# A change to a kernel

A Trainium2 kernel in Tile for eight cores. Each change is traced through the code before it is run; then its result is given, and at the end why.

## The inputs

From the reference program:

~~~python
kernel_name = 'mk_conv_preact_d2_conv_nchw512_8a238e'
~~~

The reference program's inputs, by name, type and shape, before any split over the cores:

~~~text
x: bfloat16 [8, 512, 32, 32]
L0_conv_cv1_w: bfloat16 [512, 512, 1, 1]
L0_conv_cv1_bn: bfloat16 [4, 512]
L0_conv_cv2_w: bfloat16 [512, 1024, 1, 1]
L0_conv_cv2_bn: bfloat16 [4, 512]
L0_conv_m_cv1_w: bfloat16 [2, 256, 256, 3, 3]
L0_conv_m_cv1_bn: bfloat16 [2, 4, 256]
L0_conv_m_qkv_w: bfloat16 [2, 768, 256, 1, 1]
L0_conv_m_rw: bfloat16 [2, 1, 4, 64, 1, 32]
L0_conv_m_rh: bfloat16 [2, 1, 4, 64, 32, 1]
L0_conv_m_cv2_w: bfloat16 [2, 256, 256, 1, 1]
L0_conv_m_cv2_bn: bfloat16 [2, 4, 256]
L1_conv_conv: bfloat16 [512, 512, 1, 1]
L1_conv_S: bfloat16 [512, 16]
L1_conv_T: bfloat16 [512, 16]
~~~

## The kernel

This version passes the check below. Parts that the changes do not touch are left out, as marked.

~~~python
import functools
from contextlib import ExitStack
from concourse import mybir
from concourse.libnrt import (
    PhysicalAddress,
    get_dma_mask_from_physical,
    logical_to_physical_core_id,
)
BF = mybir.dt.bfloat16
F32 = mybir.dt.float32
ALU = mybir.AluOpType
ACTF = mybir.ActivationFunctionType
# ... lines 13 to 18 stand in the diff
        "L0_conv_m_cv1_w": ("hbm", "core_a", "core_b", None, None),
        "L0_conv_m_qkv_w": ("hbm", "core_a", "core_b", None, None),
        "L0_conv_m_cv2_w": ("hbm", "core_a", "core_b", None, None),
        "L0_conv_cv2_w": (None, ("core_a", "core_b", "hbm"), None, None),
        "L1_conv_conv": (None, ("core_a", "core_b"), None, None),
        "L1_conv_S": (("core_a", "core_b"), None),
    }
@functools.cache
def _to_rank0(node_id_4):
    phys = [logical_to_physical_core_id(lg, node_id_4, trn_type="TRN2") for lg in range(128)]
    plan = {}
    for lg, ps in enumerate(phys):
        r = lg % 8
        pd = phys[lg - r]
        plan[ps] = (r, pd, get_dma_mask_from_physical(ps, pd) if r else 0)
    return tuple(plan[p] for p in range(128))
def kernel(tc, ins, outs):
    with ExitStack() as es:
        _Kernel(tc, ins, outs[0], es).run()
class _Kernel:
    def __init__(self, tc, ins, out, es):
        self.tc, self.nc, self.ins, self.out, self.es = tc, tc.nc, ins, out, es
        nc = self.nc
        self.pe, self.act, self.dve, self.pool, self.sp = nc.tensor, nc.scalar, nc.vector, nc.gpsimd, nc.sync
        self.cst = es.enter_context(tc.sbuf_pool(name="cst", bufs=1))
        self.ovp = es.enter_context(tc.sbuf_pool(name="ovp", bufs=1))
        self.ov_at = 0
        self.wrk = es.enter_context(tc.sbuf_pool(name="wrk", bufs=2))
        self.psS = es.enter_context(tc.psum_pool(name="psS", bufs=2))
        self.psA = es.enter_context(tc.psum_pool(name="psA", bufs=1))
        self.psM = es.enter_context(tc.psum_pool(name="psM", bufs=2))
    def ct(self, shape, dt, name, tag=None):
        return self.cst.tile(shape, dt, name=name, tag=tag or name)
    def ov(self, shape, dt, name):
        t = self.ovp.tile(shape, dt, name=name, offset=self.ov_at)
        n = mybir.dt.size(dt)
        for d in shape[1:]:
            n *= d
        self.ov_at += (n + 31) // 32 * 32
        return t
    def wt(self, shape, dt, name, **k):
        return self.wrk.tile(shape, dt, name=name, tag=k.pop("tag", name), **k)
    def loads(self):
        ct, ins, sp, act = self.ct, self.ins, self.sp, self.act
        self.x = [ct([128, 1024], BF, f"x{c}") for c in range(4)]
        xin = ins["x"][0].rearrange("(c p) h w -> c p (h w)", p=128)
        self.bnr = self.ov([64, 128], BF, "bnr")
        self.w1n = self.ov([128, 4, 512], BF, "w1n")
        self.mw1n = self.ov([128, 1152], BF, "mw1n")
        self.qkvn = self.ov([128, 3, 128], BF, "qkvn")
        self.mw2n = self.ov([128, 128], BF, "mw2n")
        self.w2n = self.ov([128, 4, 128], BF, "w2n")
        self.wLn = self.ov([128, 4, 128], BF, "wLn")
        self.rwt = ct([128, 2, 2, 32], BF, "rwt")
        self.rht = ct([128, 2, 2, 32], BF, "rht")
        self.stt = self.ov([128, 5, 16], BF, "stt")
        pool = self.pool
        def ld(c):
            sp.dma_start(out=self.x[c][:], in_=xin[c])
        ld(0)
        ld(3)
        ld(1)
        sp.dma_start(out=self.mw1n[:], in_=ins["L0_conv_m_cv1_w"][0].rearrange("p i a b -> p (i a b)"))
        ld(2)
        sp.dma_start(out=self.w1n[:], in_=ins["L0_conv_cv1_w"].rearrange("(t p) i a b -> p t (i a b)", p=128))
        pool.dma_start(out=self.bnr[0:16], in_=ins["L0_conv_cv1_bn"].rearrange("a (t p) -> (a t) p", p=128))
        pool.dma_start(out=self.bnr[16:32], in_=ins["L0_conv_cv2_bn"].rearrange("a (t p) -> (a t) p", p=128))
        pool.dma_start(out=self.bnr[32:48], in_=ins["L0_conv_m_cv1_bn"].rearrange("n a (t p) -> (n a t) p", p=128))
        pool.dma_start(out=self.bnr[48:64], in_=ins["L0_conv_m_cv2_bn"].rearrange("n a (t p) -> (n a t) p", p=128))
        sp.dma_start(out=self.qkvn[:], in_=ins["L0_conv_m_qkv_w"][0].rearrange("(t p) i a b -> p t (i a b)", p=128))
        sp.dma_start(out=self.mw2n[:], in_=ins["L0_conv_m_cv2_w"][0].rearrange("p i a b -> p (i a b)"))
        for n in range(2):
            sp.dma_start(out=self.rwt[:, n], in_=ins["L0_conv_m_rw"][n, 0].rearrange("h d a f -> (h d) (a f)").rearrange("(t p) f -> p t f", p=128))
            sp.dma_start(out=self.rht[:, n], in_=ins["L0_conv_m_rh"][n, 0].rearrange("h d f a -> (h d) (f a)").rearrange("(t p) f -> p t f", p=128))
        sp.dma_start(out=self.stt[:, 0], in_=ins["L1_conv_S"][:, :])
        sp.dma_start(out=self.stt[:, 1:5], in_=ins["L1_conv_T"].rearrange("(t p) g -> p t g", p=128))
        sp.dma_start(out=self.wLn[:], in_=ins["L1_conv_conv"].rearrange("(t p) i a b -> p t (i a b)", p=128))
        sp.dma_start(out=self.w2n[:], in_=ins["L0_conv_cv2_w"].rearrange("(t p) i a b -> p t (i a b)", p=128))
    def constants(self):
        ct, pool, dve = self.ct, self.pool, self.dve
        self.identf = ct([128, 128], F32, "identf")
        self.ident = ct([128, 128], BF, "ident")
        pool.memset(self.identf[:], 1.0)
        pool.affine_select(out=self.identf[:], in_=self.identf[:], pattern=[[-1, 128]], base=0,
                           channel_multiplier=1, compare_op=ALU.is_equal, fill=0.0)
        pool.tensor_copy(self.ident[:], self.identf[:])
        self.gavg = ct([128, 128], F32, "gavg")
        pool.memset(self.gavg[:], 1.0 / 16.0)
        gv = self.gavg[:].rearrange("p (g s) -> p g s", s=16)
        pool.affine_select(out=gv, in_=gv, pattern=[[-16, 8], [0, 16]], base=0, channel_multiplier=1,
                           compare_op=ALU.is_ge, fill=0.0)
        pool.affine_select(out=gv, in_=gv, pattern=[[16, 8], [0, 16]], base=15, channel_multiplier=-1,
                           compare_op=ALU.is_ge, fill=0.0)
        self.onesf = ct([128, 128], F32, "onesf")
        pool.memset(self.onesf[:], 1.0)
        self.onesb = ct([128, 128], BF, "onesb")
        pool.memset(self.onesb[:], 1.0)
        self.warm = ct([128, 512], BF, "warm")
        pool.memset(self.warm[:], 0.0)
    def constants2(self):
        ct, pool = self.ct, self.pool
        self.yp = [[ct([128, 34, 34], BF, f"yp{n}{k}") for k in range(2)] for n in range(3)]
        for n in range(3):
            for k in range(2):
                self.border(self.yp[n][k])
        self.v = ct([128, 8, 4, 65], BF, "v")
        pool.memset(self.v[:, :, :, 64:65], 1.0)
        self.iota = self.ov([128, 512], F32, "l_iota")
        pool.iota(self.iota[:], pattern=[[1, 512]], base=0, channel_multiplier=0, allow_small_or_imprecise_dtypes=True)
        self.own = ct([128, 4], F32, "l_own")
        pool.iota(self.own[:], pattern=[[128, 4]], base=0, channel_multiplier=1, allow_small_or_imprecise_dtypes=True)
    def border(self, y):
# ... lines 131 to 139 stand in the diff
            for p in range(2):
                self.pool.tensor_tensor(self.rsum[n][:, p].rearrange("q (a b) -> q a b", b=32),
                                        self.rht[:, n, p, :].unsqueeze(2).to_broadcast([128, 32, 32]),
                                        self.rwt[:, n, p, :].unsqueeze(1).to_broadcast([128, 32, 32]), op=ALU.add)
    def bn_prep(self):
        ct, pe, dve, act = self.ct, self.pe, self.dve, self.act
        bnT = self.psM.tile([128, 64], BF, name="bnT", tag="m")
        pe.transpose(bnT[:], self.bnr[:], self.ident[0:64, 0:64])
        bn = ct([128, 64], F32, "bn")
        dve.tensor_copy(bn[:], bnT[:])
        self.bns = ct([128, 16], F32, "bns")
        self.bnb = ct([128, 16], F32, "bnb")
        self.hs = ct([128, 16], F32, "hs")
        self.hb = ct([128, 16], F32, "hb")
        var = ct([128, 16], F32, "bnv")
        bns, bnb = self.bns, self.bnb
        a = bn[:, 0:32].rearrange("p (s a t) -> p s a t", s=2, a=4)
        b = bn[:, 32:64].rearrange("p (s a t) -> p s a t", s=4, a=4)
        def v4(t):
            return t[:, 0:8].rearrange("p (s t) -> p s t", s=2), t[:, 8:16].rearrange("p (s t) -> p s t", s=4)
        va, vb = v4(var)
        dve.tensor_scalar_add(va, a[:, :, 3], 0.001)
        dve.tensor_scalar_add(vb, b[:, :, 3], 0.001)
        act.activation(var[:], var[:], ACTF.Sqrt)
        if True:
            dve.reciprocal(var[:], var[:])
            for src, (vv, ss, bb) in ((a, [v4(t)[0] for t in (var, bns, bnb)]), (b, [v4(t)[1] for t in (var, bns, bnb)])):
                dve.tensor_mul(ss, src[:, :, 0], vv)
                dve.tensor_mul(bb, src[:, :, 2], ss)
                dve.tensor_sub(bb, src[:, :, 1], bb)
            dve.tensor_scalar_mul(self.hs[:], bns[:], 0.5)
            dve.tensor_scalar_mul(self.hb[:], bnb[:], 0.5)
    def gn_coef(self, mom, k, name):
        dve, wt = self.dve, self.wt
        gp = self.psM.tile([128, k, 2], F32, name=f"gp{name}", tag="m")
        self.pe.matmul(gp[:].rearrange("p a b -> p (a b)"), lhsT=self.gavg[:], rhs=mom[:].rearrange("p a b -> p (a b)"),
                       start=True, stop=True)
        g = wt([128, k, 2], F32, f"g{name}")
        dve.tensor_copy(g[:], gp[:])
        v = wt([128, k], F32, f"v{name}")
        dve.tensor_mul(v[:], g[:, :, 0], g[:, :, 0])
        dve.tensor_sub(v[:], g[:, :, 1], v[:])
        dve.tensor_scalar(v[:], v[:], 0.0, 1e-5, op0=ALU.max, op1=ALU.add)
        self.act.activation(v[:], v[:], ACTF.Sqrt)
        rstd = wt([128, k], F32, f"rs{name}")
        dve.reciprocal(rstd[:], v[:])
        nb = wt([128, k], F32, f"nb{name}")
        dve.scalar_tensor_tensor(nb[:], g[:, :, 0], -1.0, rstd[:], op0=ALU.mult, op1=ALU.mult)
        return rstd, nb
    def gn1(self):
        dve, act, wt = self.dve, self.act, self.wt
        mv = wt([128, 4, 2], F32, "mv1")
        scr = wt([128, 1024], BF, "scr1", bufs=1)
        sq = wt([128, 2], F32, "sq1")
        act.activation(scr[:], self.x[3][:], ACTF.Square, accum_out=sq[:, 1:2])
        act.activation(scr[:], self.x[3][:], ACTF.Identity, accum_out=sq[:, 0:1])
        for c in range(3):
            st = wt([128, 2, 6], F32, f"st{c}")
            for h in range(2):
                dve.bn_stats(st[:, h], self.x[c][:, h * 512:(h + 1) * 512])
            dve.bn_aggr(mv[:, c], st[:].rearrange("p a b -> p (a b)"))
        m2 = wt([128, 3], F32, "m21")
# ... lines 202 to 207 left out
        self.share(0, self.g1, self.sh1)
        self.transposes([self.w1n[:, ot, it * 128:(it + 1) * 128] for it in range(4) for ot in range(4)],
                        self.w1T[:].rearrange("p a b o -> p (a b) o"), [dve])
        rs, nb = self.gn_coef(mv, 4, "n1")
        self.warm_up(6)
        self.xn = [self.ct([128, 1024], BF, f"xn{c}") for c in range(4)]
        for c in range(4):
            if c == 3:
                act.activation(self.xn[c][:], self.x[c][:], ACTF.Identity, scale=rs[:, c:c + 1], bias=nb[:, c:c + 1])
            else:
                dve.tensor_scalar(self.xn[c][:], self.x[c][:], rs[:, c:c + 1], nb[:, c:c + 1], op0=ALU.mult, op1=ALU.add)
    def transposes(self, blocks, dst, engs):
        for n, s in enumerate(range(0, len(blocks), 8)):
            b = blocks[s:s + 8]
            pt = self.psM.tile([128, 8, 128], BF, name="pt", tag="m")
            for k, ap in enumerate(b):
                self.pe.transpose(pt[:, k], ap, self.ident[:])
            e = engs[n % len(engs)]
            (self.act.copy if e is self.act else e.tensor_copy)(dst[:, s:s + len(b)], pt[:, 0:len(b)])
    def share(self, k, dst, src):
        cc = self.cc
        inc = cc.remote_dma_broadcast_einops(dst[:], src[:], remote_sem=cc.sems[k], repeat="R p f -> S p R f")
        cc.wait_inc(cc.sems[k], inc, acquire=[dst[:]])
    def l1_prep(self):
        ct, dve, act, pe, wt = self.ct, self.dve, self.act, self.pe, self.wt
        iota, own = self.iota, self.own
        stt = self.stt
        mx = ct([128, 5], F32, "l_mx")
        dve.tensor_reduce(mx[:], stt[:], axis=AX.X, op=ALU.max)
        e = ct([128, 5, 16], F32, "l_e")
        dve.tensor_tensor(e[:], stt[:], mx[:].unsqueeze(2).to_broadcast([128, 5, 16]), op=ALU.subtract)
        act.activation(e[:], e[:], ACTF.Exp)
        yield
        sm = ct([128, 5], F32, "l_sm")
        em = ct([128, 5], F32, "l_em")
        dve.tensor_reduce(sm[:], e[:], axis=AX.X, op=ALU.add)
        dve.tensor_reduce(em[:], e[:], axis=AX.X, op=ALU.max)
        gain = ct([128, 5], F32, "l_gain")
        dve.reciprocal(gain[:], sm[:])
        dve.tensor_mul(gain[:], gain[:], em[:])
        eq = ct([128, 5, 16], F32, "l_eq")
        dve.tensor_tensor(eq[:], e[:], em[:].unsqueeze(2).to_broadcast([128, 5, 16]), op=ALU.is_equal)
        dve.scalar_tensor_tensor(eq[:], eq[:], -1024.0, iota[:, 0:16].unsqueeze(1).to_broadcast([128, 5, 16]),
                                 op0=ALU.mult, op1=ALU.add)
        idx = ct([128, 5], F32, "l_idx")
        dve.tensor_reduce(idx[:], eq[:], axis=AX.X, op=ALU.min)
        dve.tensor_scalar_add(idx[:], idx[:], 1024.0)
        def row_bcast(cols, nt, dt, idm, on, name):
            dg = wt([128, 4, 128], dt, "dg")
            for t in range(nt):
                dve.tensor_scalar_mul(dg[:, t], idm[:], cols[:, t:t + 1])
            yield
            ps = self.psM.tile([128, nt * 128], F32, name="prow", tag="m")
            for t in range(nt):
                pe.matmul(ps[:, t * 128:(t + 1) * 128], lhsT=on[:], rhs=dg[:, t], start=True, stop=True)
            r = self.ov([128, nt * 128], F32, f"l_row{name}")
            dve.tensor_copy(r[:], ps[:])
            return r
        srow = yield from row_bcast(idx[:, 0:1], 1, F32, self.identf, self.onesf, "s")
        trow = yield from row_bcast(idx[:, 1:5], 4, F32, self.identf, self.onesf, "t")
        dve.scalar_tensor_tensor(trow[:], trow[:], 512.0, iota[:], op0=ALU.mult, op1=ALU.add)
        key = ct([128, 4], F32, "l_key")
# ... lines 270 to 282 stand in the diff
        wm = self.ov([128, 4, 128], BF, "l_wm")
        pm = self.ov([128, 4, 512], BF, "l_pm")
        for t in range(4):
            dve.scalar_tensor_tensor(wm[:, t], srow[:], idx[:, 1 + t:2 + t], self.wLn[:, t], op0=ALU.is_equal, op1=ALU.mult)
            dve.tensor_scalar(pm[:, t], iota[:], rr[:, t:t + 1], gain[:, 1 + t:2 + t], op0=ALU.is_equal, op1=ALU.mult)
            yield
        ps = self.psM.tile([128, 512], F32, name="pwl", tag="m")
        for t in range(4):
            pe.matmul(ps[:], lhsT=wm[:, t], rhs=pm[:, t], start=(t == 0), stop=(t == 3))
        dve.tensor_scalar_mul(self.sh3[:, 512:1024], ps[:], gain[:, 0:1])
        self.share(2, self.g3, self.sh3)
    def mw1(self, n, it, k, mt):
        return self.g1[:, mt * 4 + it * 2 + n, k * 128:(k + 1) * 128]
    def qkv(self, n, it, ot):
        return self.g2[:, (ot // 3) * 4 + it * 2 + n, (ot % 3) * 128:(ot % 3 + 1) * 128]
    def mw2(self, n, it, mt):
        return self.g2[:, mt * 4 + it * 2 + n, 384:512]
    def w2(self, it, mt):
# ... lines 301 to 346 stand in the diff
                               start=(it == 0), stop=(it == 1))
            if wh == 0:
                self.dve.tensor_copy(self.q[:, p, sl], ps[:])
            else:
                self.dve.tensor_add(self.k[:, p, sl], ps[:], self.rsum[n][:, p, sl])
    def vv(self, n, jp):
        ps = self.psM.tile([128, 2, 4, 64], F32, name="pv", tag="m")
        for jj in range(2):
            jt = 2 * jp + jj
            for half in range(2):
                for it in range(2):
                    self.pe.matmul(ps[:, jj, 2 * half:2 * half + 2].rearrange("p a b -> p (a b)"),
# ... lines 359 to 477 stand in the diff
        self.g1 = self.ov([128, 8, 1152], BF, "g1")
        self.g2 = ct([128, 8, 512], BF, "g2")
        self.g3 = ct([128, 8, 1024], BF, "g3")
        self.sh1 = self.ov([128, 1152], BF, "sh1")
        self.sh2 = self.ov([128, 512], BF, "sh2")
        self.sh3 = self.ov([128, 1024], BF, "sh3")
        self.loads()
        with tc.collective(replica_groups=ALL, shared_outs=[self.g1[:], self.g2[:], self.g3[:]], sems=3) as cc:
            self.cc = cc
            with tc.manual_schedule(engines={ET.PE, ET.Activation, ET.DVE}):
                self.compute()
        self.gather()
# ... lines 490 to 502 stand in the diff
        self.constants2()
        for h in range(2):
            for ot in (2, 3):
                self.cv1(ot, h)
# ... lines 507 to 581 stand in the diff
                if c == 2:
                    act.activation(x1n[c][:, sl], x1[c][:, sl], ACTF.Identity, scale=rs[:, c:c + 1], bias=nb[:, c:c + 1])
                elif c == 3:
                    self.pool.tensor_scalar(x1n[c][:, sl], x1[c][:, sl], rs[:, c:c + 1], nb[:, c:c + 1], op0=ALU.mult, op1=ALU.add)
                else:
                    dve.tensor_scalar(x1n[c][:, sl], x1[c][:, sl], rs[:, c:c + 1], nb[:, c:c + 1], op0=ALU.mult, op1=ALU.add)
        self.fin = [ct([128, 1024], BF, f"fin{m}", tag=f"z{m // 2}{m % 2}") for m in range(4)]
        pl = []
        for mt in range(4):
            if mt < 2:
# ... lines 592 to 599 stand in the diff
            for h in range(2):
                sl = slice(h * 512, (h + 1) * 512)
# ... lines 602 to 622 stand in the diff
        with tc.collective(replica_groups=ALL, shared_outs=[recv[:]], sems=4) as cc:
            for arm in tc.SwitchCoreId([ET.Pool, ET.SP, ET.Activation], n=128 if same else 512):
                par = arm.node_id_4 & 1
                rank, pd, mask = _to_rank0(par)[arm.pa.phys]
                pa = PhysicalAddress.from_phys(pd)
                if rank == 0:
                    cc.wait_entry_barrier(synchronizes=[recv[:]])
                    for m in range(4):
                        sp.dma_start(out=ov[m, :, 0], in_=fin[m][:])
                    n_inc = sum(_to_rank0(par)[logical_to_physical_core_id(arm.logical % 128 + s, par, trn_type="TRN2")][2].bit_count()
                                for s in range(1, 8))
                    for m in range(4):
                        cc.wait_inc(cc.sems[m], n_inc, acquire=[recv[:, m]])
                        (sp if m % 2 else act).dma_start(out=ov[m, :, 1:8], in_=recv[:, m])
                else:
                    for m in range(4):
                        cc.remote_dma(recv[:, m, rank - 1], fin[m][:], remote_sem=cc.sems[m], pid=pa.pnc,
                                      routing_id=pa.rid, dma_engine_mask=mask)
~~~

## The check

Each version is built for the chip and then run in the instruction-level simulator with its race detector on. The run must end, and the outputs must be finite and agree with the reference within bounds. A version can fail by a data race, a semaphore race, a deadlock, NaN or inf, wrong values, a read of memory that it has not written, or a refusal by the build. The simulator fills memory that was never written with NaN and refuses most reads of bytes that still belong to an earlier tile. Tile gives a tile its slot at its first write; tiles of one tag take their slots in the order in which the code first writes them, while other ready work may be reordered; a deadlock over slots is found when the kernel is built. The race detector takes semaphore waits and drains, with what follows from them, as order. Queue order serves between TensorE's matmuls and transposes, except in the row-tile case below; on another engine it does not order a compute instruction's write after an earlier compute instruction's read, whatever the distance. It also counts as data races, when nothing orders them, two engines on one PSUM bank and 32-partition quadrant, reads included; two matmuls from different row tiles of one tiling mode into one bank and quadrant; and two Pool instructions in which different Q7 cores both read or both write the same 16 partitions, the cores being counted from each operand's start partition. A wait on an engine's compute instruction covers its earlier compute instructions. Most reads of SBUF or PSUM bytes last written under another tensor's name are refused, padding included.

## Change 1, to the kernel above

~~~diff
--- before.py
+++ after.py
@@ -13,6 +13,7 @@
 AX = mybir.AxisListType
 ET = mybir.EngineType
 ALL = [list(range(8))]
+ICR = [(0, 12), (12, 12), (24, 8)]
 def input_shard_spec():
     return {
         "x": (("core_a", "core_b", "hbm"), None, None, None),
@@ -131,9 +132,9 @@
         self.pool.memset(y[:, 0:34:33, :], 0.0)
         self.pool.memset(y[:, 1:33, 0:34:33], 0.0)
     def warm_up(self, n):
-        ps = self.psA.tile([128, 2, 512], F32, name="pwu", tag="a")
+        ps = self.psA.tile([128, 512], F32, name="pwu", tag="a0")
         for _ in range(n):
-            self.pe.matmul(ps[:, 0], lhsT=self.warm[:, 0:128], rhs=self.warm[:], start=True, stop=True)
+            self.pe.matmul(ps[:], lhsT=self.warm[:, 0:128], rhs=self.warm[:], start=True, stop=True)
     def rel_pos(self):
         self.rsum = [self.ct([128, 2, 1024], BF, f"rsum{n}") for n in range(2)]
         for n in range(2):
@@ -270,13 +271,13 @@
         dve.scalar_tensor_tensor(key[:], idx[:, 1:5], 512.0, own[:], op0=ALU.mult, op1=ALU.add)
         rk = ct([128, 4], F32, "l_rk")
         for t in range(4):
-            scr = wt([128, 512], F32, "l_scr", tag="th")
+            scr = wt([128, 512], F32, "l_scr", tag="th", bufs=3)
             dve.tensor_scalar(scr[:], trow[:], key[:, t:t + 1], 0.0, op0=ALU.is_lt, op1=ALU.add, accum_out=rk[:, t:t + 1])
             yield
         rrow = yield from row_bcast(rk, 4, F32, self.identf, self.onesf, "r")
         rr = ct([128, 4], F32, "l_rr")
         for t in range(4):
-            scr = wt([128, 512], F32, "l_scr2", tag="hh")
+            scr = wt([128, 512], F32, "l_scr2", tag="hh", bufs=3)
             dve.scalar_tensor_tensor(scr[:], iota[:], rk[:, t:t + 1], rrow[:], op0=ALU.is_equal, op1=ALU.mult,
                                      accum_out=rr[:, t:t + 1])
             yield
@@ -301,46 +302,45 @@
         return self.g3[:, it, mt * 128:(mt + 1) * 128]
     def wL(self, it, mt):
         return self.g3[:, 2 * it, 512 + mt * 128:512 + (mt + 1) * 128]
-    def th_silu(self, dst, ps, si):
-        w = ps.shape[-1]
-        th = self.wt([128, 512], F32, "th")
-        hh = self.wt([128, 512], F32, "hh")
+    def silu_steps(self, ps, w, si, done):
+        th = self.wt([128, 512], F32, "th", bufs=3)
+        hh = self.wt([128, 512], F32, "hh", bufs=3)
         self.dve.tensor_scalar(hh[:, 0:w], ps, self.hs[:, si:si + 1], self.hb[:, si:si + 1], op0=ALU.mult, op1=ALU.add)
+        yield
         self.act.activation(th[:, 0:w], hh[:, 0:w], ACTF.Tanh)
-        self.dve.scalar_tensor_tensor(dst, th[:, 0:w], 1.0, hh[:, 0:w], op0=ALU.add, op1=ALU.mult)
-    def silu(self, dst, ps, si, tanh):
-        if tanh:
-            self.th_silu(dst, ps, si)
-        else:
-            self.act.activation(dst, ps, ACTF.Silu, bias=self.bnb[:, si:si + 1], scale=self.bns[:, si:si + 1])
-    def cv1(self, ot, h, tanh=False):
+        yield
+        done(th[:, 0:w], hh[:, 0:w])
+    def silu(self, dst, ps, si):
+        self.act.activation(dst, ps, ACTF.Silu, bias=self.bnb[:, si:si + 1], scale=self.bns[:, si:si + 1])
+    def cv1(self, ot, h):
         ps = self.psM.tile([128, 512], F32, name="pc1", tag="m")
         for it in range(4):
             self.pe.matmul(ps[:], lhsT=self.w1T[:, it, ot], rhs=self.xn[it][:, h * 512:(h + 1) * 512],
                            start=(it == 0), stop=(it == 3))
         if ot >= 2:
-            self.act.activation(self.yp[0][ot - 2][:, 1 + 16 * h:17 + 16 * h, 1:33],
-                                ps[:].rearrange("p (a b) -> p a b", b=32), ACTF.Silu,
-                                bias=self.bnb[:, ot:ot + 1], scale=self.bns[:, ot:ot + 1])
+            self.silu(self.yp[0][ot - 2][:, 1 + 16 * h:17 + 16 * h, 1:33], ps[:].rearrange("p (a b) -> p a b", b=32), ot)
         else:
-            self.silu(self.t1[ot][:, h * 512:(h + 1) * 512], ps[:], ot, tanh)
+            self.silu(self.t1[ot][:, h * 512:(h + 1) * 512], ps[:], ot)
     def conv(self, n, mt, r0, nr, tanh):
         y = self.yp[n]
         box = {}
         def mm(it, k):
             if "ps" not in box:
                 box["ps"] = self.psM.tile([128, 512], F32, name="pcv", tag="m")
-            ps = box["ps"]
+            ps = box["ps"][:, 0:nr * 32]
             dy, dx = k // 3, k % 3
-            self.pe.matmul(ps[:, 0:nr * 32], lhsT=self.mw1(n, it, k, mt),
-                           rhs=y[it][:, r0 + dy:r0 + dy + nr, dx:dx + 32],
+            self.pe.matmul(ps, lhsT=self.mw1(n, it, k, mt), rhs=y[it][:, r0 + dy:r0 + dy + nr, dx:dx + 32],
                            start=(it == 0 and k == 0), stop=(it == 1 and k == 8))
             if it == 1 and k == 8:
-                self.silu(self.z[n][mt][:, r0 * 32:(r0 + nr) * 32], ps[:, 0:nr * 32], 8 + 2 * n + mt, tanh)
+                dst = self.z[n][mt][:, r0 * 32:(r0 + nr) * 32]
+                if not tanh:
+                    return self.silu(dst, ps, 8 + 2 * n + mt)
+                return self.silu_steps(ps, nr * 32, 8 + 2 * n + mt, lambda th, hh: self.dve.scalar_tensor_tensor(
+                    dst, th, 1.0, hh, op0=ALU.add, op1=ALU.mult))
         return [(nr * 32 / 1950, functools.partial(mm, it, k)) for it in range(2) for k in range(9)]
-    def qk(self, n, p, h):
+    def qk(self, n, p, h, which=(0, 1)):
         sl = slice(h * 512, (h + 1) * 512)
-        for wh in range(2):
+        for wh in which:
             ps = self.psM.tile([128, 512], F32, name="pqk", tag="m")
             for it in range(2):
                 self.pe.matmul(ps[:], lhsT=self.qkv(n, it, 2 * wh + p), rhs=self.z[n][it][:, sl],
@@ -359,119 +359,181 @@
                                    lhsT=self.z[n][it][:, jt * 128:(jt + 1) * 128], rhs=self.qkv(n, it, 4 + half),
                                    start=(it == 0), stop=(it == 1))
         self.dve.tensor_copy(self.v[:, 2 * jp:2 * jp + 2, :, 0:64], ps[:])
-    def cv2_rhs(self, it, h):
+    def cv2_rhs(self, it, c):
+        r0, nr = ICR[c]
         if it < 2:
-            return self.t1[it][:, h * 512:(h + 1) * 512]
-        return self.yp[(it - 2) // 2][it % 2][:, 1 + 16 * h:17 + 16 * h, 1:33]
-    def cv2_part(self, mt, h):
+            return self.t1[it][:, r0 * 32:(r0 + nr) * 32]
+        return self.yp[(it - 2) // 2][it % 2][:, 1 + r0:1 + r0 + nr, 1:33]
+    def cv2_mm(self, ps, mt, it, c):
+        self.pe.matmul(ps, lhsT=self.w2(it, mt), rhs=self.cv2_rhs(it, c), start=(it == 0), stop=(it == 7))
+    def cv2(self, mt, c):
         box = {}
+        w = ICR[c][1] * 32
         def mm(it):
             if it == 0:
                 box["ps"] = self.psM.tile([128, 512], F32, name="pc2", tag="m")
-            self.pe.matmul(box["ps"][:], lhsT=self.w2(it, mt), rhs=self.cv2_rhs(it, h), start=(it == 0), stop=(it == 5))
+            self.cv2_mm(box["ps"][:, 0:w], mt, it, c)
+            if it == 7:
+                return self.cv2_steps(box["ps"][:, 0:w], mt, c)
+        return [(w / 1950, functools.partial(mm, it)) for it in range(8)]
+    def cv2_part(self, mt, c):
+        box = {}
+        w = ICR[c][1] * 32
+        sl = slice(ICR[c][0] * 32, ICR[c][0] * 32 + w)
+        def mm(it):
+            if it == 0:
+                box["ps"] = self.psM.tile([128, 512], F32, name="pc2", tag="m")
+            self.pe.matmul(box["ps"][:, 0:w], lhsT=self.w2(it, mt), rhs=self.cv2_rhs(it, c), start=(it == 0), stop=(it == 5))
             if it == 5:
-                self.dve.tensor_copy(self.acc[mt][:, h * 512:(h + 1) * 512], box["ps"][:])
-        return [(0.263, functools.partial(mm, it)) for it in range(6)]
-    def cv2_fin(self, mt, h, tanh):
-        sl = slice(h * 512, (h + 1) * 512)
-        ps = self.psM.tile([128, 512], F32, name="pc3", tag="m")
-        for it in (6, 7):
-            self.pe.matmul(ps[:], lhsT=self.w2(it, mt), rhs=self.cv2_rhs(it, h), start=(it == 6), stop=(it == 7))
-        u = self.wt([128, 512], F32, "u")
-        self.dve.tensor_add(u[:], ps[:], self.acc[mt][:, sl])
-        sv = self.wt([128, 512], F32, "sv")
-        self.silu(sv[:], u[:], 4 + mt, tanh)
-        self.x1_stats(mt, h, sv)
-    def x1_stats(self, mt, h, sv, sq_dve=False):
-        sl = slice(h * 512, (h + 1) * 512)
-        x1 = self.acc[mt]
-        self.dve.scalar_tensor_tensor(x1[:, sl], sv[:], 1.0, self.x[mt][:, sl], op0=ALU.mult, op1=ALU.add,
-                                      accum_out=self.sums[:, mt, 0, h:h + 1])
+                self.dve.tensor_copy(self.x1[mt][:, sl], box["ps"][:, 0:w])
+        return [(w / 1950, functools.partial(mm, it)) for it in range(6)]
+    def cv2_fin(self, mt, c):
+        box = {}
+        w = ICR[c][1] * 32
+        sl = slice(ICR[c][0] * 32, ICR[c][0] * 32 + w)
+        def mm(it):
+            if it == 6:
+                box["ps"] = self.psM.tile([128, 512], F32, name="pc3", tag="m")
+            self.pe.matmul(box["ps"][:, 0:w], lhsT=self.w2(it, mt), rhs=self.cv2_rhs(it, c), start=(it == 6), stop=(it == 7))
+            if it == 7:
+                u = self.wt([128, 512], F32, "u")
+                self.dve.tensor_add(u[:, 0:w], box["ps"][:, 0:w], self.x1[mt][:, sl])
+                return self.cv2_steps(u[:, 0:w], mt, c)
+        return [(w / 1950, functools.partial(mm, it)) for it in (6, 7)]
+    def cv2_steps(self, ps, mt, c):
+        def done(th, hh):
+            sv = self.wt([128, 512], F32, "sv")
+            self.dve.scalar_tensor_tensor(sv[:, 0:ps.shape[-1]], th, 1.0, hh, op0=ALU.add, op1=ALU.mult)
+            self.x1_sum(mt, c, sv)
+        yield from self.silu_steps(ps, ps.shape[-1], 4 + mt, done)
+        yield
+        self.x1_sq(mt, c)
+    def x1_sum(self, mt, c, sv):
+        r0, nr = ICR[c]
+        sl = slice(r0 * 32, (r0 + nr) * 32)
+        self.dve.scalar_tensor_tensor(self.x1[mt][:, sl], sv[:, 0:nr * 32], 1.0, self.x[mt][:, sl], op0=ALU.mult,
+                                      op1=ALU.add, accum_out=self.sums[:, mt, 0, c:c + 1])
+    def x1_sq(self, mt, c, dve=False):
+        r0, nr = ICR[c]
+        x1 = self.x1[mt][:, r0 * 32:(r0 + nr) * 32]
         scr = self.wt([128, 512], BF, "sqs")
-        acc = self.sums[:, mt, 1, h:h + 1]
-        if sq_dve:
-            self.dve.scalar_tensor_tensor(scr[:], x1[:, sl], 1.0, x1[:, sl], op0=ALU.mult, op1=ALU.mult, accum_out=acc)
+        acc = self.sums[:, mt, 1, c:c + 1]
+        if dve:
+            self.dve.scalar_tensor_tensor(scr[:, 0:nr * 32], x1, 1.0, x1, op0=ALU.mult, op1=ALU.mult, accum_out=acc)
         else:
-            self.act.activation(scr[:], x1[:, sl], ACTF.Square, accum_out=acc)
-    def attention(self, n, pre, fill, plan):
+            self.act.activation(scr[:, 0:nr * 32], x1, ACTF.Square, accum_out=acc)
+    def advance(self):
+        for t in list(self.tasks):
+            if next(t, self) is self:
+                self.tasks.remove(t)
+    def spend(self, fill, us):
+        while fill and us > 0:
+            c, f = fill.pop(0)
+            g = f()
+            us -= c
+            if g is not None and next(g, self) is not self:
+                self.tasks.append(g)
+        return us
+    def drain(self, fill, gap=1.0):
+        while fill or self.tasks:
+            self.advance()
+            self.spend(fill, gap)
+    def attention(self, n, pre, fills):
         pe, act, dve = self.pe, self.act, self.dve
         q, k, v = self.q, self.k, self.v
-        steps = [(h, p, jt) for h in range(2) for p in range(2) for jt in range(8)]
-        ps_of, a_of = {}, {}
+        steps = [(c, p, jt) for c in range(3) for p in range(2) for jt in range(8)]
+        a_of = {}
         self.ao = {}
-        pav = {}
+        acc = {}
         def S(s):
-            h, p, jt = steps[s]
+            c, p, jt = steps[s]
+            r0, nr = ICR[c]
+            w = nr * 32
             ps = self.psS.tile([128, 2, 512], F32, name="pss", tag="s")
             for e in range(2):
-                pe.matmul(ps[:, e], lhsT=k[e * 64:(e + 1) * 64, p, jt * 128:(jt + 1) * 128],
-                          rhs=q[e * 64:(e + 1) * 64, p, h * 512:(h + 1) * 512], start=True, stop=True)
-            a = self.wt([128, 2, 512], BF, "a", bufs=4)
-            act.activation(a[:], ps[:], ACTF.Exp, scale=0.125)
+                pe.matmul(ps[:, e, 0:w], lhsT=k[e * 64:(e + 1) * 64, p, jt * 128:(jt + 1) * 128],
+                          rhs=q[e * 64:(e + 1) * 64, p, r0 * 32:r0 * 32 + w], start=True, stop=True)
+            a = self.wt([128, 2, 384], BF, "a", bufs=4)
+            act.activation(a[:, :, 0:w], ps[:, :, 0:w], ACTF.Exp, scale=0.125)
             a_of[s] = a
         def AV(s):
-            h, p, jt = steps[s]
+            c, p, jt = steps[s]
+            nb = ICR[c][1] // 4
             if jt == 0:
-                pav[0] = self.psA.tile([128, 2, 512], F32, name="pav", tag="a")
+                acc[0] = [self.psA.tile([128, 512], F32, name="pav", tag=f"a{l}") for l in range(2)]
             a = a_of.pop(s)
-            for ib in range(4):
+            for ib in range(nb):
                 for e in range(2):
-                    c0 = ((ib % 2) * 2 + e) * 65
-                    pe.matmul(pav[0][:, ib // 2, c0:c0 + 65], lhsT=a[:, e, ib * 128:(ib + 1) * 128],
-                              rhs=v[:, jt, 2 * p + e, :], start=(jt == 0 and ib % 2 == 0 and e == 0), stop=(jt == 7),
-                              skip_group_check=True)
+                    c0 = (ib * 2 + e) * 65
+                    for l in range(2):
+                        pe.matmul(acc[0][l][:, c0:c0 + 65], lhsT=a[l * 64:(l + 1) * 64, e, ib * 128:(ib + 1) * 128],
+                                  rhs=v[l * 64:(l + 1) * 64, jt, 2 * p + e, :], start=(jt == 0 and c0 == 0), stop=(jt == 7),
+                                  skip_group_check=True)
             if jt == 7:
+                w = nb * 130
                 if p == 0:
-                    self.ao[h] = self.wt([128, 4, 256], BF, "ao")
-                for bk in range(2):
-                    pv4 = pav[0][:, bk, 0:260].rearrange("p (a b) -> p a b", b=65)
-                    rc = self.wt([128, 4, 1], F32, "rc")
-                    dve.reciprocal(rc[:], pv4[:, :, 64:65])
-                    dve.tensor_mul(self.ao[h][:, 2 * bk:2 * bk + 2, p * 128:(p + 1) * 128].rearrange("p a (e d) -> p a e d", d=64),
-                                   pv4[:, :, 0:64].rearrange("p (a e) d -> p a e d", e=2),
-                                   rc[:].rearrange("p (a e) o -> p a e o", e=2).to_broadcast([128, 2, 2, 64]))
-        debt = 0.0
+                    self.ao[c] = self.wt([128, 3, 256], BF, "ao")
+                sm = self.wt([128, 390], F32, "av1")
+                dve.tensor_copy(sm[:, 0:w], acc[0][0][:, 0:w])
+                dve.tensor_add(sm[:, 0:w], sm[:, 0:w], acc[0][1][:, 0:w])
+                s3 = sm[:, 0:w].rearrange("p (a b) -> p a b", b=65)
+                rc = self.wt([128, 6, 1], F32, "rc")
+                dve.reciprocal(rc[:, 0:2 * nb], s3[:, :, 64:65])
+                dve.tensor_mul(self.ao[c][:, 0:nb, p * 128:(p + 1) * 128].rearrange("p a (e d) -> p a e d", d=64),
+                               s3[:, :, 0:64].rearrange("p (a e) d -> p a e d", e=2),
+                               rc[:, 0:2 * nb].rearrange("p (a e) o -> p a e o", e=2).to_broadcast([128, nb, 2, 64]))
         N = len(steps)
-        for f in pre.get(0, []):
-            f()
+        def ahead(s):
+            for f in pre.get(s, []):
+                g = f()
+                if g is not None:
+                    self.tasks.append(g)
+        ahead(0)
         S(0)
         for s in range(N):
-            for f in pre.get(s + 1, []):
-                f()
+            ahead(s + 1)
             if s + 1 < N:
                 S(s + 1)
             if s >= 1:
                 AV(s - 1)
-            debt += plan
-            while debt > 0 and fill:
-                c, f = fill.pop(0)
-                f()
-                debt -= c
+            self.advance()
+            for a, b, fill in fills:
+                if a <= s <= b and ((s - a) % 2 == 1 or s == b):
+                    self.spend(fill, 1e9 if s == b else sum(c for c, _ in fill) * 2 / (b - s + 2))
         AV(N - 1)
-    def epi_T(self, h):
+    def epi(self, n, c):
+        r0, nr = ICR[c]
+        w, nb = nr * 32, nr // 4
+        aoT = self.wt([128, 2, 384], BF, "aoT")
         for p in range(2):
-            self.epi_T1(h, p)
-    def epi_T1(self, h, p):
-        if p == 0:
-            self.aoT = self.wt([128, 2, 512], BF, "aoT")
-        if True:
-            pt = self.psM.tile([128, 512], BF, name="pat", tag="m")
-            for ib in range(4):
-                self.pe.transpose(pt[:, ib * 128:(ib + 1) * 128], self.ao[h][:, ib, p * 128:(p + 1) * 128], self.ident[:])
-            self.dve.tensor_copy(self.aoT[:, p], pt[:])
-    def epi_M(self, n, h):
+            pt = self.psM.tile([128, 384], BF, name="pat", tag="m")
+            for ib in range(nb):
+                self.pe.transpose(pt[:, ib * 128:(ib + 1) * 128], self.ao[c][:, ib, p * 128:(p + 1) * 128], self.ident[:])
+            self.dve.tensor_copy(aoT[:, p, 0:w], pt[:, 0:w])
+            yield
+        pend = []
+        def finish(mt):
+            def done(th, hh):
+                zs = self.wt([128, 384], BF, "zs")
+                self.dve.scalar_tensor_tensor(zs[:, 0:w], th, 1.0, hh, op0=ALU.add, op1=ALU.mult)
+                self.dve.tensor_add(self.yp[n + 1][mt][:, 1 + r0:1 + r0 + nr, 1:33], self.yp[n][mt][:, 1 + r0:1 + r0 + nr, 1:33],
+                                    zs[:, 0:w].rearrange("p (a b) -> p a b", b=32))
+            return done
         for mt in range(2):
-            self.epi_M1(n, h, mt)
-    def epi_M1(self, n, h, mt):
-        if True:
             ps = self.psM.tile([128, 512], F32, name="pm2", tag="m")
             for p in range(2):
-                self.pe.matmul(ps[:], lhsT=self.mw2(n, p, mt), rhs=self.aoT[:, p], start=(p == 0), stop=(p == 1))
-            zs = self.wt([128, 512], BF, "zs")
-            self.th_silu(zs[:], ps[:], 12 + 2 * n + mt)
-            self.dve.tensor_add(self.yp[n + 1][mt][:, 1 + 16 * h:17 + 16 * h, 1:33],
-                                self.yp[n][mt][:, 1 + 16 * h:17 + 16 * h, 1:33],
-                                zs[:].rearrange("p (a b) -> p a b", b=32))
+                self.pe.matmul(ps[:, 0:w], lhsT=self.mw2(n, p, mt), rhs=aoT[:, p, 0:w], start=(p == 0), stop=(p == 1))
+            for g in list(pend):
+                if next(g, self) is self:
+                    pend.remove(g)
+            pend.append(self.silu_steps(ps[:, 0:w], w, 12 + 2 * n + mt, finish(mt)))
+            next(pend[-1])
+            yield
+        while pend:
+            for g in list(pend):
+                if next(g, self) is self:
+                    pend.remove(g)
+            yield
     def run(self):
         tc = self.tc
         ct = self.ct
@@ -490,13 +552,14 @@
     def compute(self):
         ct, pe, act, dve = self.ct, self.pe, self.act, self.dve
         P = functools.partial
+        self.tasks = []
         self.w1T = self.ov([128, 4, 4, 128], BF, "w1T")
         self.t1 = [ct([128, 1024], BF, f"t1{k}") for k in range(2)]
         self.z = [[ct([128, 1024], BF, f"z{n}{k}") for k in range(2)] for n in range(2)]
         self.q = self.ov([128, 2, 1024], BF, "q")
         self.k = self.ov([128, 2, 1024], BF, "k")
-        self.acc = [ct([128, 1024], F32, f"acc{m}") for m in range(4)]
-        self.sums = ct([128, 4, 2, 2], F32, "sums")
+        self.x1 = [ct([128, 1024], F32, f"x1{m}") for m in range(4)]
+        self.sums = ct([128, 4, 2, 3], F32, "sums")
         self.constants()
         self.gn1()
         self.bn_prep()
@@ -507,75 +570,51 @@
         self.transposes([self.qkvn[:, t] for t in range(3)] + [self.mw2n[:]],
                         self.sh2[:].rearrange("p (k o) -> p k o", o=128), [dve])
         self.share(1, self.g2, self.sh2)
-        for h in range(2):
-            for ot in (0, 1):
-                self.cv1(ot, h)
         self.rel_pos()
         self.transposes([self.w2n[:, t] for t in range(4)], self.sh3[:, 0:512].rearrange("p (k o) -> p k o", o=128), [dve])
-        side = self.l1_prep()
-        cnt = 0
-        for r in ((0, 16), (16, 16)):
-            for mt in range(2):
-                for _, f in self.conv(0, mt, *r, tanh=False):
-                    f()
-                    cnt += 1
-                    if cnt % 3 == 0:
-                        next(side, None)
-        for _ in side:
-            pass
+        for mt in range(2):
+            for _, f in self.conv(0, mt, 0, 16, tanh=False):
+                f()
         def pre_of(n):
-            return {0: [P(self.qk, n, 0, 0), P(self.vv, n, 0)], 2: [P(self.qk, n, 0, 1)], 3: [P(self.vv, n, 1)],
-                    5: [P(self.vv, n, 2)], 6: [P(self.qk, n, 1, 0)], 7: [P(self.vv, n, 3)], 9: [P(self.qk, n, 1, 1)],
-                    19: [P(self.epi_T1, 0, 0)], 20: [P(self.epi_T1, 0, 1)], 22: [P(self.epi_M1, n, 0, 0)],
-                    24: [P(self.epi_M1, n, 0, 1)]}
-        R0, R1, R2 = (0, 15), (15, 9), (24, 8)
-        self.attention(0, pre_of(0), [], 0)
-        c00 = self.conv(1, 0, *R0, tanh=False)
-        c01 = self.conv(1, 1, *R0, tanh=False)
-        for _, f in c00[:6]:
-            f()
-        self.epi_T(1)
-        for _, f in c00[6:12]:
-            f()
-        self.epi_M(0, 1)
-        for _, f in c00[12:] + c01:
-            f()
-        for r in (R1, R2):
-            for mt in range(2):
-                for _, f in self.conv(1, mt, *r, tanh=False):
-                    f()
-        fill = []
-        for mt in range(4):
-            fill += self.cv2_part(mt, 0)
+            return {0: [P(self.qk, n, 0, 0), P(self.vv, n, 0)], 3: [P(self.vv, n, 1)],
+                    4: [self.advance, P(self.qk, n, 1, 0), self.advance, self.advance, self.advance, P(self.qk, n, 0, 1)],
+                    5: [P(self.vv, n, 2)], 7: [P(self.vv, n, 3)], 10: [P(self.qk, n, 1, 1)],
+                    19: [P(self.epi, n, 0)], 35: [P(self.epi, n, 1)]}
+        def conv(n, r0, nr):
+            return self.conv(n, 0, r0, nr, True) + self.conv(n, 1, r0, nr, True)
+        pre = pre_of(0)
+        pre[6] = [self.l1_prep]
+        c20, c21 = conv(1, 0, 11), conv(1, 11, 12)
+        self.attention(0, pre, [(0, 2, conv(0, 16, 16)), (8, 26, self.cv1_fill()), (28, 42, c20), (44, 47, c21[:10])])
+        c21 = c21[10:]
+        self.finish_attention(0, c21)
+        self.drain(c21)
         pre = pre_of(1)
-        for mt in range(4):
-            pre[26 + mt] = [P(self.cv2_fin, mt, 0, True)]
-        self.attention(1, pre, fill, 0.25)
-        self.rest_fill(fill, 1000)
+        self.attention(1, pre, [(0, 2, conv(1, 23, 9)), (8, 26, [u for mt in range(4) for u in self.cv2_part(mt, 1)]),
+                                (28, 42, [u for mt in range(4) for u in self.cv2(mt, 0)]),
+                                (44, 47, [u for mt in range(4) for u in self.cv2_fin(mt, 1)])])
         late, pss = [], []
+        w = ICR[2][1] * 32
         for mt in range(4):
             if mt % 2 == 0:
                 t = self.psS.tile([128, 2, 512], F32, name="pc4", tag="s")
-            pss.append(t[:, mt % 2])
-            late += [(0.263, P(self.cv2_mm, pss[mt], mt, it)) for it in range(6)]
-        self.rest_fill(late, 1.3)
-        self.epi_T(1)
-        self.rest_fill(late, 1.0)
-        self.epi_M(1, 1)
-        self.rest_fill(late, 1000)
+            pss.append(t[:, mt % 2, 0:w])
+            late += [(w / 1950, P(self.cv2_mm, pss[mt], mt, it, 2)) for it in range(6)]
+        self.finish_attention(1, late)
         for mt in range(4):
             for it in (6, 7):
-                self.cv2_mm(pss[mt], mt, it)
+                self.cv2_mm(pss[mt], mt, it, 2)
             sv = self.wt([128, 512], F32, "sv")
-            self.silu(sv[:], pss[mt], 4 + mt, False)
-            self.x1_stats(mt, 1, sv, sq_dve=(mt >= 2))
+            self.silu(sv[:, 0:w], pss[mt], 4 + mt)
+            self.x1_sum(mt, 2, sv)
+            self.x1_sq(mt, 2, dve=(mt >= 2))
         mom = ct([128, 4, 2], F32, "mom2")
-        dve.tensor_tensor(mom[:], self.sums[:, :, :, 0], self.sums[:, :, :, 1], op=ALU.add)
+        dve.tensor_reduce(mom[:], self.sums[:], axis=AX.X, op=ALU.add)
         dve.tensor_scalar_mul(mom[:], mom[:], 1.0 / 1024.0)
         self.warm_up(8)
         rs, nb = self.gn_coef(mom, 4, "n2")
         x1n = [ct([128, 1024], BF, f"x1n{c}", tag=f"xn{c}") for c in range(4)]
-        x1 = self.acc
+        x1 = self.x1
         for h in range(2):
             sl = slice(h * 512, (h + 1) * 512)
             for c in range(4):
@@ -592,8 +631,7 @@
                 t = self.psS.tile([128, 2, 512], F32, name="pl", tag="s")
                 pl.append([t[:, 0], t[:, 1]])
             elif mt == 2:
-                t = self.psA.tile([128, 2, 512], F32, name="pl", tag="a")
-                pl.append([t[:, 0], t[:, 1]])
+                pl.append([self.psA.tile([128, 512], F32, name="pl", tag=f"a{l}")[:] for l in range(2)])
             else:
                 pl.append([self.psM.tile([128, 512], F32, name="pl", tag="m")[:] for _ in range(2)])
         for mt in range(4):
@@ -602,21 +640,27 @@
                 for it in range(4):
                     pe.matmul(pl[mt][h], lhsT=self.wL(it, mt), rhs=x1n[it][:, sl], start=(it == 0), stop=(it == 3))
                 dve.tensor_add(self.fin[mt][:, sl], pl[mt][h], x1[mt][:, sl])
-    def cv2_mm(self, ps, mt, it):
-        self.pe.matmul(ps, lhsT=self.w2(it, mt), rhs=self.cv2_rhs(it, 1), start=(it == 0), stop=(it == 7))
-    def rest_fill(self, fill, us):
-        while fill and us > 0:
-            c, f = fill.pop(0)
-            f()
-            us -= c
-    def rest_fill(self, fill, us):
-        while fill and us > 0:
-            c, f = fill.pop(0)
-            f()
-            us -= c
+    def finish_attention(self, n, fill):
+        self.spend(fill, 1.5)
+        self.tasks.append(self.epi(n, 2))
+        self.drain(fill, 0.6)
+    def cv1_fill(self):
+        out = []
+        for ot in range(2):
+            for h in range(2):
+                box = {}
+                def mm(it, ot=ot, h=h, box=box):
+                    sl = slice(h * 512, (h + 1) * 512)
+                    if it == 0:
+                        box["ps"] = self.psM.tile([128, 512], F32, name="pc1", tag="m")
+                    self.pe.matmul(box["ps"][:], lhsT=self.w1T[:, it, ot], rhs=self.xn[it][:, sl], start=(it == 0), stop=(it == 3))
+                    if it == 3:
+                        return self.silu_steps(box["ps"][:], 512, ot, lambda th, hh: self.dve.scalar_tensor_tensor(
+                            self.t1[ot][:, sl], th, 1.0, hh, op0=ALU.add, op1=ALU.mult))
+                out += [(0.263, functools.partial(mm, it)) for it in range(4)]
+        return out
     def gather(self):
         tc, sp, act, fin = self.tc, self.sp, self.act, self.fin
-        print("ov bytes", self.ov_at)
         recv = self.ovp.tile([128, 4, 7, 1024], BF, name="recv", offset=0)
         ov = self.out.rearrange("b (m p) h w -> m p b (h w)", p=128)
         same = _to_rank0(0) == _to_rank0(1)
~~~

### Trace

1. Hunks in order.
 - `ICR` is added: chunks of 12, 12 and 8 image rows.
 - `warm_up` uses one psA bank, tag "a0".
 - `l_scr`/`l_scr2` (tags "th", "hh") get bufs=3.
 - `silu_steps` becomes a generator; `cv1` and `conv` follow; `qk` gains `which`.
 - `cv2`, `cv2_part`, `cv2_fin`, `cv2_steps`, `x1_sum`, `x1_sq` work per chunk.
 - `advance`/`spend`/`drain` run a task list.
 - `attention` has 48 steps, and AV is split by row half into psA "a0"/"a1"; `epi` becomes a generator.
 - `compute` gets new `pre` and fill tables; `acc` becomes `x1`; `sums` is [4,2,3].
 - The final `pl` takes a0/a1; `finish_attention` and `cv1_fill` are added; a print goes.

2. PSUM banks. psS has 2 slots of 2 banks = 4, psM 2, psA "a0"+"a1" 2: total 8 of 8. The old "a" was one 2-bank tile, so the count is unchanged.

3. Do the split AV matmuls put two row tiles into one bank? `lhsT=a[l * 64:(l + 1) * 64, ...]` writes `acc[0][l]`, so l=0 goes only to a0 and l=1 only to a1. In S, e=0 and e=1 write `ps[:, e, 0:w]`, and e strides 512 fp32, one whole bank. `warm_up` and `pl` use all 128 rows in a0/a1, a different tiling mode. The bank separation settles this.

4. Accumulation in AV. c0 runs 0, 65, ..., 325, ending at 390 of 512 columns. `start=(jt == 0 and c0 == 0)` fires once per bank, first in that bank. The Trainium skill's PSUM page says first_mm clears the whole bank's bits and later matmuls overwrite where the bit is clear; the other blocks overwrite at jt=0 and add for jt=1..7. At nb=2, columns 0..259 are written and w=260 is read. `tensor_copy(sm, acc0)` then `tensor_add(sm, sm, acc1)` has one PSUM input. The ones column is summed over both halves too, so the denominator is whole.

5. Is z[0] rows 16..31 written before `qk(0,0,1)` reads it? The fill (0,2) has 36 units of 0.263. At s=1 it spends two thirds, about 24 units: mt0 ends and its hh is written. At s=2 `advance` gives mt0's tanh, then the rest is spent and mt1's hh written. At s=3 `ahead(4)` runs: first advance, mt0 writes z and mt1 does tanh; `qk(1,0)` reads columns 0:512; second advance, mt1 writes z; then `qk(0,1)`. S(4), the first user of k columns 512+, follows. vv(2) at s=4 precedes AV(4) at s=5; vv(3) at s=6 precedes AV(6) at s=7; `qk(1,1)` at s=9 precedes S(12).

6. The yp rows. `epi(0,0)` is appended at s=18, after AV(15) at s=16. Its advances: s=18 p0, 19 p1, 20 mt0 hh, 21 mt0 tanh and mt1 hh, 22 mt0 done, 23 mt1 done. c20 = conv(1,0,11) needs image rows 0..11 and starts at s=29. `epi(0,1)` runs s=34..39; c21 needs rows 10..23 and starts at s=45. conv(1,23,9) needs chunk 2, which the final drain completes. Before attention 1 z[1] holds rows 0..22, and `qk(1,0,0)` reads rows 0..15. Every row has its writer first.

7. Can "hh" (3 slots) hold four live tiles and block DVE? Each lives from its start to two advances later.
 - cv1_fill spends 2 units at s=9, 11, ..., 21, then 1 at 23 and 25; groups end at s=11, 15, 19, 25.
 - At s=21 the epi task precedes the cv1 task of s=19: live are cv1, mt0 and the new mt1, which is 3.
 - l1_prep starts at s=5: l_scr at 8..11, l_scr2 at 13..16. Each is one instruction, beside at most one live tile.
 - c20: 5 units at each of s=29, 31, 33, 35; mt0 starts at 35. `epi(0,1)` starts hh at 36 and 37: again 3, and c20's is released later at s=37.
 - cv2(mt,0) in attention 1 ends groups at s=31, 35, 39, 42: at s=37 the count is 3, and at 39 epi's last is freed first.
 - cv2_fin: mt0 and mt1 at s=45, done at 47 before mt2 and mt3 start.
 - The drain in `finish_attention(0, c21)`: 1.5 us spends 8 units, 10+8=18 ends mt0; it is done two advances later, before epi's mt0 hh in the third.

 The peak is exactly 3, so the pool holds. "th" is written one advance later and peaks no higher.

8. psM with 2 slots. One fill tile may stay open (conv, cv1, cv2). The other users qk, vv, prow, pat, pm2 and pwl are each evacuated before the next is allocated, and `silu_steps` reads `ps` before its first yield. Fill windows do not overlap, and `late` uses psS. So two are live at most.

9. x1 and sums. Chunk 0 columns are written by `x1_sum`; chunk 1 by `cv2_part`, read by `cv2_fin`, then overwritten; chunk 2 at the end. Sums of kind 0 and 1 for c=0, 1, 2 are all written, then reduced over X from [4,2,3] to [4,2]. t1's last write is at s=27 of attention 0, before cv2 in attention 1. The `late` list has 24 units for it 0..5, exhausted by `drain`; it=6,7 follow `epi(1,2)`.

10. g3 and l1_prep. The twenty-first step runs `share(2, ...)`; `sh3[:, 0:512]` is transposed before attention and g3 is first read in attention 1. The acquire on g3 goes along unchanged.

11. SBUF bytes per partition.
 - ct: about 101,200.
 - ov: about 57,760.
 - wrk: th+hh 12,288, a 6,144, scr1 2,048, u+sv 8,192, sqs 2,048, av1 3,136, aoT+ao 6,144, zs 1,536, dg 4,096, small about 1,150: 46,782.

 The sum is about 205,750 against about 212,800, some 7 KB free; the left-out gn1 lines are not counted. The names "x10".."x13" do not clash with the "x0".."x3" tags.

12. Closures and slots. `mm` in cv1_fill binds ot, h, box as defaults, and `finish(mt)` binds mt. "a" has 4 buffers, at most 3 live. `ao[2]` is first written at s=40, after `epi(n,0)` ended at 23.

13. Forecast. The riskiest new access is the row-split AV into PSUM; `tag=f"a{l}"` keeps each row tile in its own bank. The tightest resource is "hh", which reaches 3 of 3 and never 4. No fault was met, so a pass is expected.

Verdict before the run: it passes the check (chance of passing: 80 in 100).

### Result

The version passed the check.

## Why change 1 passed

A near version deadlocked:

~~~text
concourse.bass_interp.DeadlockException: Deadlock detected!
Tile pv_478 (needed by I-479, InstMatmult from kernel.py::358) is waiting for a slot of tag 'm' of pool 'psM' (bufs=2); all of that tag's slots are held by pcv_451, pcv_470.
If the tiles on a line above must be live at the same time, raise bufs= for their tag or give some of them another tag.
Core 0, ins I-480, InstMatmult from kernel.py::358 deadlocked waiting for instruction I-479, InstMatmult from kernel.py::358 to start in instruction I-480
Core 0, ins I-481, InstMatmult from kernel.py::358 deadlocked waiting for instruction I-480, InstMatmult from kernel.py::358 to start in instruction I-481
[cut]
~~~

From that version to this one:

~~~diff
--- before.py
+++ after.py
@@ -432,5 +432,5 @@
             g = f()
             us -= c
-            if g is not None:
+            if g is not None and next(g, self) is not self:
                 self.tasks.append(g)
         return us
@@ -524,14 +524,15 @@
             for p in range(2):
                 self.pe.matmul(ps[:, 0:w], lhsT=self.mw2(n, p, mt), rhs=aoT[:, p, 0:w], start=(p == 0), stop=(p == 1))
-            pend.append(self.silu_steps(ps[:, 0:w], w, 12 + 2 * n + mt, finish(mt)))
-            yield
             for g in list(pend):
                 if next(g, self) is self:
                     pend.remove(g)
+            pend.append(self.silu_steps(ps[:, 0:w], w, 12 + 2 * n + mt, finish(mt)))
+            next(pend[-1])
+            yield
         while pend:
-            yield
             for g in list(pend):
                 if next(g, self) is self:
                     pend.remove(g)
+            yield
     def run(self):
         tc = self.tc
~~~

The tightest place is psM, `bufs=2`. `silu_steps` is a generator: calling it emits nothing, and the `tensor_scalar` that reads `ps` comes only at its first `next`. What keeps psM free is `if g is not None and next(g, self) is not self:` in `spend`, which emits that read as soon as a conv group ends.

The near version only appended the generator. At s=1 the conv(0,16,16) fill spends about two thirds of 36 units: mt0's 18 finish and mt1 opens its own `pcv` tile. At s=2 `ahead(3)` runs `vv(0, 1)` before `self.advance()`. mt0's tile still has no emitted reader and mt1's group is unfinished, so both slots are held. The message says exactly this: `pv_478` waits for tag 'm', all held by `pcv_451, pcv_470`. Taking these as mt0's and mt1's tiles is the match from the code.

In this version mt0's read precedes `vv`, so its slot frees and the `pv` tile takes it, then is copied out at once. In the near version that read could not come first: in code order it stands on DVE behind `vv`'s own `tensor_copy`, which needs `pv_478`, and mt1's remaining matmuls stand on PE behind `vv`'s. Both engines are under `tc.manual_schedule`. The build found the near deadlock, so no program reached a chip.

The second hunk gives `epi` the same immediate read through `next(pend[-1])`. Elsewhere row halves keep separate banks through `tag=f"a{l}"`, and "hh" peaks at its three slots.

The trace in hindsight. The forecast was right. Step 8 decided it: `silu_steps` reads `ps` before its first yield. It leaves unquoted the `next(g, self)` in `spend` that makes this run at once; step 5 uses it in "mt0 ends and its hh is written".

Step 10's "The twenty-first step runs `share(2, ...)`" holds if it means the attention step s=21. Counted in `l1_prep`'s own resumptions, which begin at s=5, it is the seventeenth. Nothing depends on it.

The hh counts of step 7 (3 at s=21 and s=37) and the 57,760 bytes of step 11 recount correctly. Step 11's total leaves out the unprinted gn1 lines, as it says; the pass settles that the space sufficed.

To carry over. When straight-line code becomes a generator that reads a PSUM tile, check that the first `next` runs before any other code needs a slot of that tag, counting the open accumulation tile as well.
